# A change to a kernel

A Trainium2 kernel in Tile for eight cores. Each change is traced through the code before it is run; then its result is given, and at the end why.

## The inputs

From the reference program:

~~~python
kernel_name = 'mk_adj_resnorm_d2_adj_r2_710379'
~~~

The reference program's inputs, by name, type and shape, before any split over the cores:

~~~text
x: bfloat16 [4096, 128]
adj: bfloat16 [4096, 4096]
L0_gnn_x2: bfloat16 [4096, 128]
L0_gnn_eps1: bfloat16 [1]
L0_gnn_eps2: bfloat16 [1]
L0_gnn_W1: bfloat16 [3, 128, 128]
L0_gnn_b1: bfloat16 [3, 128]
L0_gnn_W2: bfloat16 [3, 128, 128]
L0_gnn_b2: bfloat16 [3, 128]
L0_gnn_Wm: bfloat16 [128, 256]
L0_gnn_bm: bfloat16 [128]
L1_gnn_W: bfloat16 [128, 128]
L1_gnn_b: bfloat16 [128]
~~~

## The kernel

This version passes the check below.

~~~python
import concourse.bass as bass
import concourse.tile as tile
from concourse import mybir
from concourse.masks import make_identity
BF = mybir.dt.bfloat16
F32 = mybir.dt.float32
ALU = mybir.AluOpType
ACT = mybir.ActivationFunctionType
NB = 4
GROUPS = [list(range(8))]
def input_shard_spec():
    return {}
def kernel(tc, ins, outs):
    nc = tc.nc
    adj, x, x2 = ins["adj"], ins["x"], ins["L0_gnn_x2"]
    out = outs[0]
    pid = nc.partition_id()
    adj_v = adj.rearrange("(a c r m e) (q k) -> r c e q m a k", a=4, c=2, r=8, m=32, e=2, q=4)
    x_v = [t.rearrange("(q c r m e) d -> q c m r (e d)", q=4, c=2, r=8, m=32, e=2) for t in (x, x2)]
    xo_v = x.rearrange("(q c r m e) d -> q r m c (e d)", q=4, c=2, r=8, m=32, e=2)
    out_v = out.rearrange("(q c r m e) d -> q c m r (e d)", q=4, c=2, r=8, m=32, e=2)
    with (
        tc.sbuf_pool(name="const", bufs=1) as cp,
        tc.sbuf_pool(name="nat", bufs=1) as npool,
        tc.sbuf_pool(name="work", bufs=3) as wp,
        tc.psum_pool(name="pacc", bufs=4) as pacc,
        tc.psum_pool(name="pmlp", bufs=2) as pmlp,
        tc.psum_pool(name="ptu", bufs=2) as ptu,
    ):
        adjT = cp.tile([128, 8, 2, NB, 128], F32, name="adjT")
        adjTb = adjT[:].bitcast(BF).rearrange("p r c b (i e) -> p r c b i e", e=2)
        xx = cp.tile([128, 2, 8, 2, 320], BF, name="xx")
        zall = [cp.tile([128, 8, 128], BF, name=f"zall{b}") for b in range(NB)]
        yall = [cp.tile([128, 8, 256], BF, name=f"yall{b}") for b in range(2)]
        w1n = cp.tile([96, 4, 128], BF, name="w1n")
        w2n = cp.tile([96, 4, 128], BF, name="w2n")
        wmn = cp.tile([128, 256], BF, name="wmn")
        wln = cp.tile([128, 128], BF, name="wln")
        brow = cp.tile([6, 128], BF, name="brow")
        bmrow = cp.tile([1, 256], BF, name="bmrow")
        blrow = cp.tile([1, 128], BF, name="blrow")
        epsb = cp.tile([128, 2], BF, name="epsb")
        xo = cp.tile([128, 4, 128], BF, name="xo")
        ident = cp.tile([128, 128], BF, name="ident")
        ones = cp.tile([128, 128], BF, name="ones")
        make_identity(nc, ident[:])
        nc.vector.memset(ones[:], 1.0)
        nc.vector.memset(xx[:, :, :, :, 31:32], 1.0)
        nc.vector.memset(xx[:, :, :, :, 288:289], 1.0)
        epsln = cp.tile([128, 1], F32, name="epsln")
        nc.vector.memset(epsln[:], 1e-5)
        def load_x(engs, h):
            for t in range(2):
                for q in range(4):
                    engs[(t * 4 + q) % len(engs)].dma_start(
                        xx[32 * q:32 * q + 32, t, :, h, 32:288], x_v[t][q, h])
        nats = {}
        def load_adj(engs, b, h0, h1):
            nat = npool.tile([128, 4, 512 * (h1 - h0)], BF, name=f"nat{b}_{h0}")
            for q in range(4):
                engs[q % len(engs)].dma_start(
                    nat[32 * q:32 * q + 32],
                    adj_v[bass.ds(pid, 1), b // 2, b % 2, q, :, :, 512 * h0:512 * h1].rearrange("o m a c -> (o m) a c"))
            nats[b, h0] = (nat, h1)
        def transpose_adj(b, h0):
            nat, h1 = nats[b, h0]
            src = nat[:].bitcast(F32).rearrange("p a (c k) -> p a c k", k=256)
            for h in range(h0, h1):
                for a in range(4):
                    nc.vector.transpose(adjT[:, :, h, b, 32 * a:32 * a + 32],
                                        src[:, a, h - h0, :].rearrange("p (r m) -> p r m", m=32))
        S, A, P = nc.sync, nc.scalar, nc.gpsimd
        load_adj([S, A], 0, 0, 1)
        load_x([S, A], 0)
        load_adj([S, A], 1, 0, 1)
        P.dma_start(w1n[:], ins["L0_gnn_W1"].rearrange("l o i -> (l o i)").rearrange("(p s i) -> p s i", p=96, s=4))
        P.dma_start(w2n[:], ins["L0_gnn_W2"].rearrange("l o i -> (l o i)").rearrange("(p s i) -> p s i", p=96, s=4))
        P.dma_start(wmn[:], ins["L0_gnn_Wm"][:, :])
        P.dma_start(wln[:], ins["L1_gnn_W"][:, :])
        P.dma_start(brow[0:3, :], ins["L0_gnn_b1"][:, :])
        P.dma_start(brow[3:6, :], ins["L0_gnn_b2"][:, :])
        P.dma_start(bmrow[:, 0:128], ins["L0_gnn_bm"][:].unsqueeze(0))
        P.dma_start(blrow[:], ins["L1_gnn_b"][:].unsqueeze(0))
        P.dma_start(epsb[:, 0:1], ins["L0_gnn_eps1"][:].unsqueeze(0).to_broadcast([128, 1]))
        P.dma_start(epsb[:, 1:2], ins["L0_gnn_eps2"][:].unsqueeze(0).to_broadcast([128, 1]))
        for q in range(4):
            P.dma_start(xo[32 * q:32 * q + 32].rearrange("m (c e) d -> m c (e d)", c=2),
                        xo_v[q, bass.ds(pid, 1)].rearrange("o m c k -> (o m) c k"))
        load_adj([S, A], 2, 0, 1)
        load_x([S, A], 1)
        load_adj([S, A], 0, 1, 2)
        load_adj([S, A], 1, 1, 2)
        load_adj([S, A], 2, 1, 2)
        load_adj([S, A], 3, 0, 2)
        with tc.collective(replica_groups=GROUPS, shared_outs=[t[:] for t in zall + yall], sems=6) as cc:
            w1T = cp.tile([128, 384], BF, name="w1T")
            w2T = cp.tile([128, 384], BF, name="w2T")
            wcat = cp.tile([128, 2, 256], BF, name="wcat")
            rx = cp.tile([128, 256], BF, name="rx")
            xoT = cp.tile([128, 4, 128], BF, name="xoT")
            bT = cp.tile([128, 6], F32, name="bT")
            bmT = cp.tile([128, 1], BF, name="bmT")
            wsum = cp.tile([128, 128], F32, name="wsum")
            blb = cp.tile([128, 128], F32, name="blb")
            for wn, wT in ((w1n, w1T), (w2n, w2T)):
                pw = pmlp.tile([128, 4, 96], BF, name="pw", tag="mlp")
                for s in range(4):
                    nc.tensor.transpose(pw[:, s, :], wn[:, s, :], ident[0:96, 0:96])
                nc.vector.tensor_copy(wT[:].rearrange("i (p s) -> i s p", s=4), pw[:])
            pw = pmlp.tile([128, 3, 128], BF, name="pw2", tag="mlp")
            nc.tensor.transpose(pw[:, 0, :], wmn[:, 0:128], ident[:])
            nc.tensor.transpose(pw[:, 1, :], wmn[:, 128:256], ident[:])
            nc.tensor.transpose(pw[:, 2, :], wln[:], ident[:])
            nc.vector.tensor_copy(wcat[:, :, 0:128], pw[:, 0:2, :])
            nc.vector.tensor_copy(rx[:, 128:256], pw[:, 2, :])
            nc.gpsimd.tensor_copy(rx[:, 0:128], ident[:])
            pw = pmlp.tile([128, 8], BF, name="pb", tag="mlp")
            nc.tensor.transpose(pw[:, 0:6], brow[:], ident[0:6, 0:6])
            nc.tensor.transpose(pw[:, 6:7], bmrow[:, 0:128], ident[0:1, 0:1])
            nc.vector.tensor_copy(bT[:], pw[:, 0:6])
            nc.vector.tensor_copy(bmT[:], pw[:, 6:7])
            pw = pmlp.tile([128, 4, 128], F32, name="pww", tag="mlp")
            nc.tensor.matmul(pw[:, 0, :], wmn[:, 0:128], rx[:, 128:256], start=True, stop=True)
            nc.tensor.matmul(pw[:, 1, :], wmn[:, 128:256], rx[:, 128:256], start=True, stop=True)
            nc.tensor.matmul(pw[:, 2, :], ones[:], rx[:, 128:256], start=True, stop=True)
            nc.tensor.matmul(pw[:, 3, :], ones[0:1, :], blrow[:], start=True, stop=True)
            nc.vector.tensor_copy(wcat[:, :, 128:256], pw[:, 0:2, :])
            nc.vector.tensor_copy(wsum[:], pw[:, 2, :])
            nc.vector.tensor_copy(blb[:], pw[:, 3, :])
            pw = pmlp.tile([1, 128], F32, name="pbm", tag="mlp")
            nc.tensor.matmul(pw[:], bmT[:], rx[:, 128:256], start=True, stop=True)
            nc.vector.tensor_copy(bmrow[:, 128:256], pw[:])
            eps2 = cp.tile([128, 2], F32, name="eps2")
            nc.vector.tensor_scalar_add(eps2[:], epsb[:], 2.0)
            pw = pmlp.tile([128, 4, 128], BF, name="pxo", tag="mlp")
            for b in range(4):
                nc.tensor.transpose(pw[:, b, :], xo[:, b, :], ident[:])
            nc.vector.tensor_copy(xoT[:], pw[:])
            z = cp.tile([128, NB, 128], BF, name="z")
            x1b = cp.tile([128, NB, 128], F32, name="x1b")
            y = cp.tile([128, NB, 128], BF, name="y")
            dcol = cp.tile([128, NB], F32, name="dcol")
            ndcol = cp.tile([128, NB], F32, name="ndcol")
            accs = {}
            def l0(b, h):
                if b not in accs:
                    accs[b] = pacc.tile([128, 2, 130], F32, name="acc", tag="acc")
                acc = accs[b]
                for r in range(8):
                    for e in range(2):
                        nc.tensor.matmul(acc[:, :, e:e + 129], adjTb[:, r, h, b, :, e],
                                         xx[:, :, r, h, 31 + 129 * e:160 + 129 * e],
                                         start=(h == 0 and r == 0 and e == 0), stop=(h == 1 and r == 7 and e == 1),
                                         skip_group_check=True)
            def mlp(b):
                acc = accs[b]
                h = wp.tile([128, 2, 128], BF, name="h")
                nc.scalar.activation(h[:, 0, :], acc[:, 0, 1:129], ACT.Copy, scale=eps2[:, 0:1])
                nc.vector.tensor_scalar_mul(h[:, 1, :], acc[:, 1, 1:129], eps2[:, 1:2])
                deg = wp.tile([128, 5], F32, name="deg")
                nc.vector.tensor_copy(deg[:, 4:5], acc[:, 1, 0:1])
                nc.vector.scalar_tensor_tensor(deg[:, 0:1], acc[:, 1, 129:130], 1.0, deg[:, 4:5], ALU.add, ALU.add)
                nc.vector.tensor_scalar(deg[:, 1:2], deg[:, 0:1], 1e-30, None, ALU.max)
                nc.scalar.activation(deg[:, 2:3], deg[:, 1:2], ACT.Sqrt)
                nc.vector.reciprocal(deg[:, 3:4], deg[:, 2:3])
                nc.vector.scalar_tensor_tensor(dcol[:, b:b + 1], deg[:, 0:1], 0.0, deg[:, 3:4], ALU.is_gt, ALU.mult)
                nc.vector.tensor_scalar_mul(ndcol[:, b:b + 1], dcol[:, b:b + 1], -1.0)
                tu = ptu.tile([128, 256], F32, name="tu", tag="tu")
                nc.tensor.matmul(tu[:], xoT[:, b, :], rx[:], start=True, stop=False)
                nc.tensor.matmul(tu[:], ones[0:1, :], bmrow[:], start=False, stop=False)
                pt = pmlp.tile([128, 2, 128], BF, name="pt", tag="mlp")
                nc.tensor.transpose(pt[:, 0, :], h[:, 0, :], ident[:])
                nc.tensor.transpose(pt[:, 1, :], h[:, 1, :], ident[:])
                hT = wp.tile([128, 2, 128], BF, name="hT")
                nc.vector.tensor_copy(hT[:], pt[:])
                for l in range(3):
                    pm = pmlp.tile([128, 2, 128], F32, name="pm", tag="mlp")
                    nc.tensor.matmul(pm[:, 0, :], w1T[:, l * 128:(l + 1) * 128], hT[:, 0, :], start=True, stop=True)
                    nc.tensor.matmul(pm[:, 1, :], w2T[:, l * 128:(l + 1) * 128], hT[:, 1, :], start=True, stop=True)
                    hT = wp.tile([128, 2, 128], BF, name="hT")
                    nc.scalar.activation(hT[:, 0, :], pm[:, 0, :], ACT.Relu, bias=bT[:, l:l + 1])
                    nc.vector.tensor_scalar(hT[:, 1, :], pm[:, 1, :], bT[:, 3 + l:4 + l], 0.0, ALU.add, ALU.max)
                nc.tensor.matmul(tu[:], hT[:, 0, :], wcat[:, 0, :], start=False, stop=False)
                nc.tensor.matmul(tu[:], hT[:, 1, :], wcat[:, 1, :], start=False, stop=True)
                st = wp.tile([128, 6], F32, name="st")
                nc.vector.bn_stats(st[:], tu[:, 0:128])
                mv = wp.tile([128, 2], F32, name="mv")
                nc.vector.bn_aggr(mv[:], st[:])
                sr = wp.tile([128, 3], F32, name="sr")
                nc.scalar.activation(sr[:, 0:1], mv[:, 1:2], ACT.Sqrt, bias=epsln[:])
                u = wp.tile([128, 128], F32, name="u")
                nc.vector.scalar_tensor_tensor(u[:], wsum[:], mv[:, 0:1], tu[:, 128:256], ALU.mult, ALU.subtract)
                nc.vector.reciprocal(sr[:, 1:2], sr[:, 0:1])
                nc.vector.tensor_scalar(z[:, b, :], u[:], sr[:, 1:2], ndcol[:, b:b + 1], ALU.mult, ALU.mult)
                x1 = wp.tile([128, 128], F32, name="x1")
                nc.vector.tensor_scalar(x1[:], tu[:, 0:128], mv[:, 0:1], sr[:, 1:2], ALU.subtract, ALU.mult)
                nc.gpsimd.tensor_add(x1b[:, b, :], x1[:], blb[:])
                inc = cc.remote_dma_broadcast_einops(zall[b][:], z[:, b, :], remote_sem=cc.sems[b], repeat="R p f -> S p R f")
                cc.wait_inc(cc.sems[b], inc, acquire=[zall[b][:]])
            pouts = {}
            def l1(b, q):
                if q not in pouts:
                    pouts[q] = pacc.tile([128, 128], F32, name="pout", tag="acc")
                    nc.tensor.matmul(pouts[q][:], ident[:], z[:, q, :], start=True, stop=False, skip_group_check=True)
                for r in range(8):
                    nc.tensor.matmul(pouts[q][:], adjTb[:, r, b // 2, q, :, b % 2], zall[b][:, r, :],
                                     start=False, stop=(b == NB - 1 and r == 7), skip_group_check=True)
            def final(q):
                t = wp.tile([128, 128], F32, name="t")
                nc.vector.scalar_tensor_tensor(t[:], pouts[q][:], dcol[:, q:q + 1], x1b[:, q, :], ALU.mult, ALU.add)
                st = wp.tile([128, 6], F32, name="st")
                nc.vector.bn_stats(st[:], t[:])
                mv = wp.tile([128, 2], F32, name="mv")
                nc.vector.bn_aggr(mv[:], st[:])
                sr = wp.tile([128, 3], F32, name="sr")
                nc.scalar.activation(sr[:, 0:1], mv[:, 1:2], ACT.Sqrt, bias=epsln[:])
                nc.vector.reciprocal(sr[:, 1:2], sr[:, 0:1])
                nc.vector.tensor_scalar(y[:, q, :], t[:], mv[:, 0:1], sr[:, 1:2], ALU.subtract, ALU.mult)
                if q % 2:
                    c = q // 2
                    inc = cc.remote_dma_broadcast_einops(yall[c][:], y[:, q - 1:q + 1, :].rearrange("p e d -> p (e d)"),
                                                         remote_sem=cc.sems[4 + c], repeat="R p f -> S p R f")
                    cc.wait_inc(cc.sems[4 + c], inc, acquire=[yall[c][:]])
                    for k in range(4):
                        [nc.sync, nc.scalar][k % 2].dma_start(out_v[k, c], yall[c][32 * k:32 * k + 32])
            transpose_adj(0, 0)
            l0(0, 0)
            transpose_adj(1, 0)
            l0(1, 0)
            transpose_adj(2, 0)
            l0(2, 0)
            transpose_adj(0, 1)
            l0(0, 1)
            transpose_adj(1, 1)
            mlp(0)
            l0(1, 1)
            transpose_adj(2, 1)
            mlp(1)
            l0(2, 1)
            transpose_adj(3, 0)
            mlp(2)
            l0(3, 0)
            l0(3, 1)
            mlp(3)
            for b in range(NB):
                for q in range(NB):
                    l1(b, q)
            for q in range(NB):
                final(q)
~~~

## The check

Each version is built for the chip and then run in the instruction-level simulator with its race detector on. The run must end, and the outputs must be finite and agree with the reference within bounds. A version can fail by a data race, a semaphore race, a deadlock, NaN or inf, wrong values, a read of memory that it has not written, or a refusal by the build. The simulator fills memory that was never written with NaN and refuses most reads of bytes that still belong to an earlier tile. Tile gives a tile its slot at its first write; tiles of one tag take their slots in the order in which the code first writes them, while other ready work may be reordered; a deadlock over slots is found when the kernel is built.

## Change 1, to the kernel above

~~~diff
--- before.py
+++ after.py
@@ -11,25 +11,27 @@
 def input_shard_spec():
     return {}
 def kernel(tc, ins, outs):
+    with tc.manual_schedule():
+        kernel_body(tc, ins, outs)
+def kernel_body(tc, ins, outs):
     nc = tc.nc
     adj, x, x2 = ins["adj"], ins["x"], ins["L0_gnn_x2"]
     out = outs[0]
-    pid = nc.partition_id()
-    adj_v = adj.rearrange("(a c r m e) (q k) -> r c e q m a k", a=4, c=2, r=8, m=32, e=2, q=4)
-    x_v = [t.rearrange("(q c r m e) d -> q c m r (e d)", q=4, c=2, r=8, m=32, e=2) for t in (x, x2)]
-    xo_v = x.rearrange("(q c r m e) d -> q r m c (e d)", q=4, c=2, r=8, m=32, e=2)
-    out_v = out.rearrange("(q c r m e) d -> q c m r (e d)", q=4, c=2, r=8, m=32, e=2)
+    S, A, P = nc.sync, nc.scalar, nc.gpsimd
+    adj_v = adj.rearrange("(o a m r e) (c q k) -> r o e c q m a k", o=2, a=4, m=32, r=8, e=2, c=2, q=4)
+    x_v = [t.rearrange("(c p j e) d -> c p j (e d)", c=2, p=128, j=8, e=2) for t in (x, x2)]
+    xo_v = x.rearrange("(c p r e) d -> r p c (e d)", c=2, p=128, r=8, e=2)
+    out_v = out.rearrange("(c p r e) d -> c p r (e d)", c=2, p=128, r=8, e=2)
     with (
         tc.sbuf_pool(name="const", bufs=1) as cp,
-        tc.sbuf_pool(name="nat", bufs=1) as npool,
         tc.sbuf_pool(name="work", bufs=3) as wp,
         tc.psum_pool(name="pacc", bufs=4) as pacc,
         tc.psum_pool(name="pmlp", bufs=2) as pmlp,
-        tc.psum_pool(name="ptu", bufs=2) as ptu,
+        tc.psum_pool(name="ptu", bufs=1) as ptu,
     ):
         adjT = cp.tile([128, 8, 2, NB, 128], F32, name="adjT")
         adjTb = adjT[:].bitcast(BF).rearrange("p r c b (i e) -> p r c b i e", e=2)
-        xx = cp.tile([128, 2, 8, 2, 320], BF, name="xx")
+        xx = cp.tile([128, 2, 2, 8, 320], BF, name="xx")
         zall = [cp.tile([128, 8, 128], BF, name=f"zall{b}") for b in range(NB)]
         yall = [cp.tile([128, 8, 256], BF, name=f"yall{b}") for b in range(2)]
         w1n = cp.tile([96, 4, 128], BF, name="w1n")
@@ -41,162 +43,192 @@
         blrow = cp.tile([1, 128], BF, name="blrow")
         epsb = cp.tile([128, 2], BF, name="epsb")
         xo = cp.tile([128, 4, 128], BF, name="xo")
+        wtmp = cp.tile([128, 1], F32, name="wtmp")
         ident = cp.tile([128, 128], BF, name="ident")
         ones = cp.tile([128, 128], BF, name="ones")
-        make_identity(nc, ident[:])
+        half = cp.tile([128, 1], F32, name="half")
+        epsln = cp.tile([128, 1], F32, name="epsln")
+        zero = cp.tile([128, 1], F32, name="zero")
+        nat = [[cp.tile([128, 4, 512], BF, name=f"nat{b}_{c}") for c in range(2)] for b in range(NB)]
+        tus = [ptu.tile([128, 2, 256], F32, name=f"tu{k}") for k in range(2)]
+        def load_x(eng, t, c, g):
+            eng.dma_start(xx[:, t, c, 4 * g:4 * g + 4, 32:288], x_v[t][c, :, 4 * g:4 * g + 4, :])
+        def load_adj(eng, pid, b, c, qs):
+            for q in qs:
+                eng.dma_start(
+                    nat[b][c][32 * q:32 * q + 32],
+                    adj_v[bass.ds(pid, 1), b // 2, b % 2, c, q].rearrange("o m a k -> (o m) a k"))
         nc.vector.memset(ones[:], 1.0)
         nc.vector.memset(xx[:, :, :, :, 31:32], 1.0)
         nc.vector.memset(xx[:, :, :, :, 288:289], 1.0)
-        epsln = cp.tile([128, 1], F32, name="epsln")
+        nc.vector.memset(half[:], 0.5)
         nc.vector.memset(epsln[:], 1e-5)
-        def load_x(engs, h):
-            for t in range(2):
-                for q in range(4):
-                    engs[(t * 4 + q) % len(engs)].dma_start(
-                        xx[32 * q:32 * q + 32, t, :, h, 32:288], x_v[t][q, h])
-        nats = {}
-        def load_adj(engs, b, h0, h1):
-            nat = npool.tile([128, 4, 512 * (h1 - h0)], BF, name=f"nat{b}_{h0}")
-            for q in range(4):
-                engs[q % len(engs)].dma_start(
-                    nat[32 * q:32 * q + 32],
-                    adj_v[bass.ds(pid, 1), b // 2, b % 2, q, :, :, 512 * h0:512 * h1].rearrange("o m a c -> (o m) a c"))
-            nats[b, h0] = (nat, h1)
-        def transpose_adj(b, h0):
-            nat, h1 = nats[b, h0]
-            src = nat[:].bitcast(F32).rearrange("p a (c k) -> p a c k", k=256)
-            for h in range(h0, h1):
-                for a in range(4):
-                    nc.vector.transpose(adjT[:, :, h, b, 32 * a:32 * a + 32],
-                                        src[:, a, h - h0, :].rearrange("p (r m) -> p r m", m=32))
-        S, A, P = nc.sync, nc.scalar, nc.gpsimd
-        load_adj([S, A], 0, 0, 1)
-        load_x([S, A], 0)
-        load_adj([S, A], 1, 0, 1)
+        nc.vector.memset(zero[:], 0.0)
+        load_x(S, 0, 0, 0)
+        pida = A.partition_id()
+        load_x(S, 1, 0, 0)
+        pids = S.partition_id()
+        pidp = P.partition_id()
+        load_adj(A, pida, 0, 0, (0, 1, 2, 3))
+        A.activation(wtmp[:], half[:], ACT.Sqrt)
+        load_x(S, 0, 0, 1)
+        load_x(S, 1, 0, 1)
+        load_adj(S, pids, 1, 0, (0, 1))
+        load_adj(P, pidp, 1, 0, (2, 3))
+        make_identity(nc, ident[:])
+        load_adj(S, pids, 2, 0, (0, 1))
+        load_adj(P, pidp, 2, 0, (2, 3))
+        load_adj(S, pids, 3, 0, (0, 1))
         P.dma_start(w1n[:], ins["L0_gnn_W1"].rearrange("l o i -> (l o i)").rearrange("(p s i) -> p s i", p=96, s=4))
         P.dma_start(w2n[:], ins["L0_gnn_W2"].rearrange("l o i -> (l o i)").rearrange("(p s i) -> p s i", p=96, s=4))
+        load_adj(P, pidp, 3, 0, (2, 3))
         P.dma_start(wmn[:], ins["L0_gnn_Wm"][:, :])
         P.dma_start(wln[:], ins["L1_gnn_W"][:, :])
         P.dma_start(brow[0:3, :], ins["L0_gnn_b1"][:, :])
         P.dma_start(brow[3:6, :], ins["L0_gnn_b2"][:, :])
+        P.dma_start(epsb[:, 0:1], ins["L0_gnn_eps1"][:].unsqueeze(0).to_broadcast([128, 1]))
+        P.dma_start(epsb[:, 1:2], ins["L0_gnn_eps2"][:].unsqueeze(0).to_broadcast([128, 1]))
         P.dma_start(bmrow[:, 0:128], ins["L0_gnn_bm"][:].unsqueeze(0))
         P.dma_start(blrow[:], ins["L1_gnn_b"][:].unsqueeze(0))
-        P.dma_start(epsb[:, 0:1], ins["L0_gnn_eps1"][:].unsqueeze(0).to_broadcast([128, 1]))
-        P.dma_start(epsb[:, 1:2], ins["L0_gnn_eps2"][:].unsqueeze(0).to_broadcast([128, 1]))
-        for q in range(4):
-            P.dma_start(xo[32 * q:32 * q + 32].rearrange("m (c e) d -> m c (e d)", c=2),
-                        xo_v[q, bass.ds(pid, 1)].rearrange("o m c k -> (o m) c k"))
-        load_adj([S, A], 2, 0, 1)
-        load_x([S, A], 1)
-        load_adj([S, A], 0, 1, 2)
-        load_adj([S, A], 1, 1, 2)
-        load_adj([S, A], 2, 1, 2)
-        load_adj([S, A], 3, 0, 2)
+        P.dma_start(xo[:].rearrange("p (c e) d -> p c (e d)", c=2),
+                    xo_v[bass.ds(pidp, 1)].rearrange("o p c k -> (o p) c k"))
+        load_x(S, 0, 1, 0)
+        load_x(S, 1, 1, 0)
+        load_adj(S, pids, 0, 1, (0, 1))
+        load_adj(P, pidp, 0, 1, (2, 3))
+        load_x(S, 0, 1, 1)
+        load_x(S, 1, 1, 1)
+        for b in range(1, NB):
+            load_adj(S, pids, b, 1, (0, 1))
+            load_adj(P, pidp, b, 1, (2, 3))
         with tc.collective(replica_groups=GROUPS, shared_outs=[t[:] for t in zall + yall], sems=6) as cc:
             w1T = cp.tile([128, 384], BF, name="w1T")
             w2T = cp.tile([128, 384], BF, name="w2T")
             wcat = cp.tile([128, 2, 256], BF, name="wcat")
             rx = cp.tile([128, 256], BF, name="rx")
+            wlc = cp.tile([128, 128], BF, name="wlc")
+            wmean = cp.tile([128, 2], F32, name="wmean")
             xoT = cp.tile([128, 4, 128], BF, name="xoT")
             bT = cp.tile([128, 6], F32, name="bT")
             bmT = cp.tile([128, 1], BF, name="bmT")
-            wsum = cp.tile([128, 128], F32, name="wsum")
             blb = cp.tile([128, 128], F32, name="blb")
-            for wn, wT in ((w1n, w1T), (w2n, w2T)):
-                pw = pmlp.tile([128, 4, 96], BF, name="pw", tag="mlp")
-                for s in range(4):
-                    nc.tensor.transpose(pw[:, s, :], wn[:, s, :], ident[0:96, 0:96])
-                nc.vector.tensor_copy(wT[:].rearrange("i (p s) -> i s p", s=4), pw[:])
-            pw = pmlp.tile([128, 3, 128], BF, name="pw2", tag="mlp")
-            nc.tensor.transpose(pw[:, 0, :], wmn[:, 0:128], ident[:])
-            nc.tensor.transpose(pw[:, 1, :], wmn[:, 128:256], ident[:])
-            nc.tensor.transpose(pw[:, 2, :], wln[:], ident[:])
-            nc.vector.tensor_copy(wcat[:, :, 0:128], pw[:, 0:2, :])
-            nc.vector.tensor_copy(rx[:, 128:256], pw[:, 2, :])
-            nc.gpsimd.tensor_copy(rx[:, 0:128], ident[:])
-            pw = pmlp.tile([128, 8], BF, name="pb", tag="mlp")
-            nc.tensor.transpose(pw[:, 0:6], brow[:], ident[0:6, 0:6])
-            nc.tensor.transpose(pw[:, 6:7], bmrow[:, 0:128], ident[0:1, 0:1])
-            nc.vector.tensor_copy(bT[:], pw[:, 0:6])
-            nc.vector.tensor_copy(bmT[:], pw[:, 6:7])
-            pw = pmlp.tile([128, 4, 128], F32, name="pww", tag="mlp")
-            nc.tensor.matmul(pw[:, 0, :], wmn[:, 0:128], rx[:, 128:256], start=True, stop=True)
-            nc.tensor.matmul(pw[:, 1, :], wmn[:, 128:256], rx[:, 128:256], start=True, stop=True)
-            nc.tensor.matmul(pw[:, 2, :], ones[:], rx[:, 128:256], start=True, stop=True)
-            nc.tensor.matmul(pw[:, 3, :], ones[0:1, :], blrow[:], start=True, stop=True)
-            nc.vector.tensor_copy(wcat[:, :, 128:256], pw[:, 0:2, :])
-            nc.vector.tensor_copy(wsum[:], pw[:, 2, :])
-            nc.vector.tensor_copy(blb[:], pw[:, 3, :])
-            pw = pmlp.tile([1, 128], F32, name="pbm", tag="mlp")
-            nc.tensor.matmul(pw[:], bmT[:], rx[:, 128:256], start=True, stop=True)
-            nc.vector.tensor_copy(bmrow[:, 128:256], pw[:])
             eps2 = cp.tile([128, 2], F32, name="eps2")
-            nc.vector.tensor_scalar_add(eps2[:], epsb[:], 2.0)
-            pw = pmlp.tile([128, 4, 128], BF, name="pxo", tag="mlp")
-            for b in range(4):
-                nc.tensor.transpose(pw[:, b, :], xo[:, b, :], ident[:])
-            nc.vector.tensor_copy(xoT[:], pw[:])
             z = cp.tile([128, NB, 128], BF, name="z")
             x1b = cp.tile([128, NB, 128], F32, name="x1b")
             y = cp.tile([128, NB, 128], BF, name="y")
             dcol = cp.tile([128, NB], F32, name="dcol")
-            ndcol = cp.tile([128, NB], F32, name="ndcol")
             accs = {}
-            def l0(b, h):
+            def warmup(n):
+                pd = pmlp.tile([128, 128], F32, name="pd", tag="mlp")
+                for _ in range(n):
+                    nc.tensor.matmul(pd[:], ones[:], ones[:], start=True, stop=True)
+            def transpose_adj(b, c):
+                src = nat[b][c][:].bitcast(F32).rearrange("p a (m j) -> p a j m", j=8)
+                dst = adjT[:, :, c, b, :].rearrange("p j (a m) -> p a j m", a=4)
+                for g in range(2):
+                    for a in range(4):
+                        nc.vector.transpose(dst[:, a, 4 * g:4 * g + 4], src[:, a, 4 * g:4 * g + 4])
+            def l0(b, c, js):
                 if b not in accs:
                     accs[b] = pacc.tile([128, 2, 130], F32, name="acc", tag="acc")
                 acc = accs[b]
-                for r in range(8):
+                for j in js:
                     for e in range(2):
-                        nc.tensor.matmul(acc[:, :, e:e + 129], adjTb[:, r, h, b, :, e],
-                                         xx[:, :, r, h, 31 + 129 * e:160 + 129 * e],
-                                         start=(h == 0 and r == 0 and e == 0), stop=(h == 1 and r == 7 and e == 1),
+                        nc.tensor.matmul(acc[:, :, e:e + 129], adjTb[:, j, c, b, :, e],
+                                         xx[:, :, c, j, 31 + 129 * e:160 + 129 * e],
+                                         start=(c == 0 and j == 0 and e == 0), stop=(c == 1 and j == 7 and e == 1),
                                          skip_group_check=True)
+            def weights1():
+                for wn, wT in ((w1n, w1T), (w2n, w2T)):
+                    pw = pmlp.tile([128, 4, 96], BF, name="pw", tag="mlp")
+                    for s in range(4):
+                        nc.tensor.transpose(pw[:, s, :], wn[:, s, :], ident[0:96, 0:96])
+                    A.copy(wT[:].rearrange("i (p s) -> i s p", s=4), pw[:])
+            def weights2():
+                nc.vector.tensor_reduce(wmean[:, 0:1], wln[:], mybir.AxisListType.X, ALU.add)
+                nc.vector.tensor_scalar_mul(wmean[:, 1:2], wmean[:, 0:1], 1.0 / 128)
+                nc.vector.tensor_scalar(wlc[:], wln[:], wmean[:, 1:2], None, ALU.subtract)
+                nc.vector.tensor_scalar_add(eps2[:], epsb[:], 2.0)
+                pw = pmlp.tile([128, 3, 128], BF, name="pw2", tag="mlp")
+                nc.tensor.transpose(pw[:, 0, :], wmn[:, 0:128], ident[:])
+                nc.tensor.transpose(pw[:, 1, :], wmn[:, 128:256], ident[:])
+                nc.tensor.transpose(pw[:, 2, :], wlc[:], ident[:])
+                pw2 = pmlp.tile([128, 8], BF, name="pb", tag="mlp")
+                nc.tensor.transpose(pw2[:, 0:6], brow[:], ident[0:6, 0:6])
+                nc.tensor.transpose(pw2[:, 6:7], bmrow[:, 0:128], ident[0:1, 0:1])
+                A.copy(rx[:, 128:256], pw[:, 2, :])
+                A.copy(wcat[:, :, 0:128], pw[:, 0:2, :])
+                A.copy(bmT[:], pw2[:, 6:7])
+                A.copy(bT[:], pw2[:, 0:6])
+                P.tensor_copy(rx[:, 0:128], ident[:])
+            def weights3():
+                pw = pmlp.tile([128, 4, 128], F32, name="pww", tag="mlp")
+                nc.tensor.matmul(pw[:, 0, :], wmn[:, 0:128], rx[:, 128:256], start=True, stop=True)
+                nc.tensor.matmul(pw[:, 1, :], wmn[:, 128:256], rx[:, 128:256], start=True, stop=True)
+                nc.tensor.matmul(pw[:, 2, :], ones[0:1, :], blrow[:], start=True, stop=True)
+                nc.tensor.matmul(pw[0:1, 3, :], bmT[:], rx[:, 128:256], start=True, stop=True)
+                A.copy(bmrow[:, 128:256], pw[0:1, 3, :])
+                A.copy(wcat[:, :, 128:256], pw[:, 0:2, :])
+                A.copy(blb[:], pw[:, 2, :])
+                pw = pmlp.tile([128, 4, 128], BF, name="pxo", tag="mlp")
+                for b in range(4):
+                    nc.tensor.transpose(pw[:, b, :], xo[:, b, :], ident[:])
+                A.copy(xoT[:], pw[:])
+            def prefill():
+                for b in range(4):
+                    tu = tus[b // 2]
+                    nc.tensor.matmul(tu[:, b % 2, :], xoT[:, b, :], rx[:], start=(b % 2 == 0), stop=False,
+                                     skip_group_check=True)
+                    nc.tensor.matmul(tu[:, b % 2, :], ones[0:1, :], bmrow[:], start=False, stop=False,
+                                     skip_group_check=True)
+            def rsqrt(dst, src, eps):
+                A.activation(dst, src, ACT.Sqrt, bias=eps)
+                nc.vector.reciprocal(dst, dst)
             def mlp(b):
                 acc = accs[b]
+                tu = tus[b // 2][:, b % 2, :]
                 h = wp.tile([128, 2, 128], BF, name="h")
-                nc.scalar.activation(h[:, 0, :], acc[:, 0, 1:129], ACT.Copy, scale=eps2[:, 0:1])
-                nc.vector.tensor_scalar_mul(h[:, 1, :], acc[:, 1, 1:129], eps2[:, 1:2])
-                deg = wp.tile([128, 5], F32, name="deg")
-                nc.vector.tensor_copy(deg[:, 4:5], acc[:, 1, 0:1])
-                nc.vector.scalar_tensor_tensor(deg[:, 0:1], acc[:, 1, 129:130], 1.0, deg[:, 4:5], ALU.add, ALU.add)
-                nc.vector.tensor_scalar(deg[:, 1:2], deg[:, 0:1], 1e-30, None, ALU.max)
-                nc.scalar.activation(deg[:, 2:3], deg[:, 1:2], ACT.Sqrt)
-                nc.vector.reciprocal(deg[:, 3:4], deg[:, 2:3])
-                nc.vector.scalar_tensor_tensor(dcol[:, b:b + 1], deg[:, 0:1], 0.0, deg[:, 3:4], ALU.is_gt, ALU.mult)
-                nc.vector.tensor_scalar_mul(ndcol[:, b:b + 1], dcol[:, b:b + 1], -1.0)
-                tu = ptu.tile([128, 256], F32, name="tu", tag="tu")
-                nc.tensor.matmul(tu[:], xoT[:, b, :], rx[:], start=True, stop=False)
-                nc.tensor.matmul(tu[:], ones[0:1, :], bmrow[:], start=False, stop=False)
+                A.activation(h[:, 0, :], acc[:, 0, 1:129], ACT.Copy, scale=eps2[:, 0:1])
+                A.activation(h[:, 1, :], acc[:, 1, 1:129], ACT.Copy, scale=eps2[:, 1:2])
+                yield
                 pt = pmlp.tile([128, 2, 128], BF, name="pt", tag="mlp")
                 nc.tensor.transpose(pt[:, 0, :], h[:, 0, :], ident[:])
                 nc.tensor.transpose(pt[:, 1, :], h[:, 1, :], ident[:])
                 hT = wp.tile([128, 2, 128], BF, name="hT")
-                nc.vector.tensor_copy(hT[:], pt[:])
+                A.copy(hT[:], pt[:])
+                deg = wp.tile([128, 4], F32, name="deg")
+                A.activation(deg[:, 0:2], acc[:, 0, 0:130:129], ACT.Identity, bias=half[:])
+                P.tensor_scalar(deg[:, 2:3], deg[:, 0:1], deg[:, 1:2], 1e-30, ALU.add, ALU.max)
+                rsqrt(deg[:, 3:4], deg[:, 2:3], zero[:])
+                P.tensor_scalar(dcol[:, b:b + 1], deg[:, 2:3], 1e-30, deg[:, 3:4], ALU.is_gt, ALU.mult)
+                yield
                 for l in range(3):
                     pm = pmlp.tile([128, 2, 128], F32, name="pm", tag="mlp")
                     nc.tensor.matmul(pm[:, 0, :], w1T[:, l * 128:(l + 1) * 128], hT[:, 0, :], start=True, stop=True)
                     nc.tensor.matmul(pm[:, 1, :], w2T[:, l * 128:(l + 1) * 128], hT[:, 1, :], start=True, stop=True)
                     hT = wp.tile([128, 2, 128], BF, name="hT")
-                    nc.scalar.activation(hT[:, 0, :], pm[:, 0, :], ACT.Relu, bias=bT[:, l:l + 1])
-                    nc.vector.tensor_scalar(hT[:, 1, :], pm[:, 1, :], bT[:, 3 + l:4 + l], 0.0, ALU.add, ALU.max)
-                nc.tensor.matmul(tu[:], hT[:, 0, :], wcat[:, 0, :], start=False, stop=False)
-                nc.tensor.matmul(tu[:], hT[:, 1, :], wcat[:, 1, :], start=False, stop=True)
+                    A.activation(hT[:, 0, :], pm[:, 0, :], ACT.Relu, bias=bT[:, l:l + 1])
+                    if b == 3:
+                        nc.vector.tensor_scalar(hT[:, 1, :], pm[:, 1, :], bT[:, 3 + l:4 + l], 0.0, ALU.add, ALU.max)
+                    else:
+                        A.activation(hT[:, 1, :], pm[:, 1, :], ACT.Relu, bias=bT[:, 3 + l:4 + l])
+                    yield
+                nc.tensor.matmul(tu, hT[:, 0, :], wcat[:, 0, :], start=False, stop=False, skip_group_check=True)
+                nc.tensor.matmul(tu, hT[:, 1, :], wcat[:, 1, :], start=False, stop=True, skip_group_check=True)
                 st = wp.tile([128, 6], F32, name="st")
                 nc.vector.bn_stats(st[:], tu[:, 0:128])
                 mv = wp.tile([128, 2], F32, name="mv")
                 nc.vector.bn_aggr(mv[:], st[:])
                 sr = wp.tile([128, 3], F32, name="sr")
-                nc.scalar.activation(sr[:, 0:1], mv[:, 1:2], ACT.Sqrt, bias=epsln[:])
-                u = wp.tile([128, 128], F32, name="u")
-                nc.vector.scalar_tensor_tensor(u[:], wsum[:], mv[:, 0:1], tu[:, 128:256], ALU.mult, ALU.subtract)
-                nc.vector.reciprocal(sr[:, 1:2], sr[:, 0:1])
-                nc.vector.tensor_scalar(z[:, b, :], u[:], sr[:, 1:2], ndcol[:, b:b + 1], ALU.mult, ALU.mult)
-                x1 = wp.tile([128, 128], F32, name="x1")
-                nc.vector.tensor_scalar(x1[:], tu[:, 0:128], mv[:, 0:1], sr[:, 1:2], ALU.subtract, ALU.mult)
-                nc.gpsimd.tensor_add(x1b[:, b, :], x1[:], blb[:])
+                rsqrt(sr[:, 0:1], mv[:, 1:2], epsln[:])
+                nc.vector.tensor_scalar(z[:, b, :], tu[:, 128:256], sr[:, 0:1], dcol[:, b:b + 1], ALU.mult, ALU.mult)
                 inc = cc.remote_dma_broadcast_einops(zall[b][:], z[:, b, :], remote_sem=cc.sems[b], repeat="R p f -> S p R f")
                 cc.wait_inc(cc.sems[b], inc, acquire=[zall[b][:]])
+                P.tensor_scalar(sr[:, 1:2], mv[:, 0:1], sr[:, 0:1], -1.0, ALU.mult, ALU.mult)
+                x1 = wp.tile([128, 128], F32, name="x1")
+                A.activation(x1[:], tu[:, 0:128], ACT.Identity, scale=sr[:, 0:1], bias=sr[:, 1:2])
+                P.tensor_add(x1b[:, b, :], x1[:], blb[:])
+                yield
             pouts = {}
             def l1(b, q):
                 if q not in pouts:
@@ -213,37 +245,57 @@
                 mv = wp.tile([128, 2], F32, name="mv")
                 nc.vector.bn_aggr(mv[:], st[:])
                 sr = wp.tile([128, 3], F32, name="sr")
-                nc.scalar.activation(sr[:, 0:1], mv[:, 1:2], ACT.Sqrt, bias=epsln[:])
-                nc.vector.reciprocal(sr[:, 1:2], sr[:, 0:1])
-                nc.vector.tensor_scalar(y[:, q, :], t[:], mv[:, 0:1], sr[:, 1:2], ALU.subtract, ALU.mult)
+                rsqrt(sr[:, 0:1], mv[:, 1:2], epsln[:])
+                P.tensor_scalar(sr[:, 1:2], mv[:, 0:1], sr[:, 0:1], -1.0, ALU.mult, ALU.mult)
+                A.activation(y[:, q, :], t[:], ACT.Identity, scale=sr[:, 0:1], bias=sr[:, 1:2])
                 if q % 2:
                     c = q // 2
                     inc = cc.remote_dma_broadcast_einops(yall[c][:], y[:, q - 1:q + 1, :].rearrange("p e d -> p (e d)"),
                                                          remote_sem=cc.sems[4 + c], repeat="R p f -> S p R f")
                     cc.wait_inc(cc.sems[4 + c], inc, acquire=[yall[c][:]])
-                    for k in range(4):
-                        [nc.sync, nc.scalar][k % 2].dma_start(out_v[k, c], yall[c][32 * k:32 * k + 32])
+                    S.dma_start(out_v[c], yall[c][:])
+            def run(steps, *gens):
+                for s in steps:
+                    s()
+                    for g in gens:
+                        next(g, None)
+            warmup(40)
             transpose_adj(0, 0)
-            l0(0, 0)
+            l0(0, 0, range(8))
             transpose_adj(1, 0)
-            l0(1, 0)
+            l0(1, 0, range(8))
             transpose_adj(2, 0)
-            l0(2, 0)
+            l0(2, 0, range(8))
+            weights1()
+            transpose_adj(3, 0)
+            weights2()
+            l0(3, 0, range(8))
+            weights3()
             transpose_adj(0, 1)
-            l0(0, 1)
-            transpose_adj(1, 1)
-            mlp(0)
-            l0(1, 1)
-            transpose_adj(2, 1)
-            mlp(1)
-            l0(2, 1)
-            transpose_adj(3, 0)
-            mlp(2)
-            l0(3, 0)
-            l0(3, 1)
-            mlp(3)
-            for b in range(NB):
-                for q in range(NB):
+            l0(0, 1, range(4))
+            prefill()
+            l0(0, 1, range(4, 8))
+            m = [mlp(b) for b in range(NB)]
+            next(m[0])
+            for b in (1, 2, 3):
+                transpose_adj(b, 1)
+                for k in range(4):
+                    l0(b, 1, (2 * k, 2 * k + 1))
+                    if b > 1:
+                        next(m[b - 2], None)
+                    next(m[b - 1], None)
+                next(m[b])
+                for g in m[b - 1:b]:
+                    next(g, None)
+            for q in range(4):
+                l1(0, q)
+                next(m[2], None)
+                next(m[3], None)
+            next(m[3], None)
+            for b in (1, 2):
+                for q in range(4):
                     l1(b, q)
-            for q in range(NB):
+                    next(m[3], None)
+            for q in range(4):
+                l1(3, q)
                 final(q)
~~~

### Trace

1. The hunks, in order.
- `kernel` wraps `kernel_body` in `tc.manual_schedule()`; the views `adj_v`, `x_v`, `xo_v`, `out_v` get a new node order.
- Pools: `nat` becomes eight `const` tiles; `ptu` goes to bufs=1 with two named tiles `tu0`, `tu1`; `xx` becomes [128, t, c, j, 320].
- New constants `wtmp`, `half`, `zero`; the loads are spread over S, A and P with a partition id for each queue.
- Weights: `wlc` (centred) replaces `wsum`; `warmup`, `weights1..3`, `prefill` and `rsqrt` are new.
- `mlp` becomes a generator with six yields; `ndcol` and `u` go; the degree comes from `acc[:, 0, 0:130:129]`.
- `final` normalises on A and P and stores with one DMA per half.
- The main sequence interleaves `l0`, `mlp` steps, `l1` and `final`. `l1` itself is unchanged.

2. Node order. Row = o·2048 + a·512 + m·16 + 2r + e, so with i = 32a+m the local row i of block b = 2o+e is node o·2048 + 16i + 2r + e. Does the column side agree? `nat` partition 32q+m holds k in 0..511; as F32 the pair index is m'·8+j. The 32×32 block transpose puts m' on partition 32q+m', so partition p, slot j, half e is column c·2048 + 16p + 2j + e. `x_v` with `(c p j e)` gives the same node. First trip (b=0, c=0, a=0, g=0) writes `adjT[:, 0:4, 0, 0, 0:32]`; last (3, 1, 3, 1) writes `[:, 4:8, 1, 3, 96:128]`. `adjTb[:, r, b // 2, q, :, b % 2]` pairs with core r's z of block b, which is that node. `out_v` and `xo_v` use the same formula. The layouts agree.

3. Space. `nat` is 8 × 4096 bytes = 32 KiB per partition, `adjT` 32 KiB, `xx` 20 KiB, `zall` and `yall` 16 KiB; far below the roughly 208 KiB the Trainium skill's SBUF page gives as usable. PSUM: 4 `acc` + 2 `mlp` + `tu0` + `tu1` = 8 banks, exactly all.

4. Shared `tu` bank. `tus[k]` is 2·256·4 = 2048 bytes, one bank. For b=0, `start=(b % 2 == 0)` clears the bits of the bank and writes columns 0..255; the bias row adds. For b=1, start is False over columns 256..511, whose bits are clear, so the product overwrites. The Trainium skill's PSUM page names this idiom: first flag only on the first matmul in the bank, disjoint columns. Later `hT` products add. b=2 and 3 repeat this in `tu1`. The numbers hold.

5. Algebra. `wlc` subtracts each output row's mean of `wln`, so x·wlc = x·W − mean·sum(W), and `z = tu·rstd·dcol` replaces the old double negation. `wmean` is F32, so the reduction is not low precision. For the degree, columns 0 and 129 hold the even and odd counts from the columns of `xx` set to 1.0 (31 and 288); 0.5 is added to each, giving the old +1. The t=0 ones are set by the same memsets. It matches.

6. Operands. P touches only `deg`, `mv`, `sr`, `dcol`, `x1`, `blb`, `ident`: all SBUF. PSUM readers are A and vector. `A.copy(bmrow[:, 128:256], pw[0:1, 3, :])` is partition 0 to partition 0. No DMA names PSUM. Nothing illegal shows.

7. Generator steps. The yields fall after h (1), after deg (2), after layers 0, 1, 2 (3, 4, 5) and at the end (6). `z[:, b, :]` is written only in step 6.
- `next(m[0])` is m0 step 1. In b=1, k=0..3 run m0 steps 2, 3, 4, 5; then m1 step 1; then `for g in m[b - 1:b]` gives m0 step 6. z0 is written.
- b=2: m1 steps 2..5, m2 step 1, m1 step 6. z1 is written.
- b=3: m2 steps 2..5, m3 step 1, m2 step 6. z2 is written.

m3 stands at step 1 when the `l1(0, q)` loop begins.

8. Slots of `acc`. Does pout3 arrive before acc3 is free? acc3's last readers are in m3 step 2 (`deg[:, 0:2]`), which runs after `l1(0, 0)`. pout3's first write is in `l1(0, 3)`, after m3 steps 2, 3 and 4. Its slot can be freed by instructions already issued, so there is no cycle.

9. What does `l1(0, q)` read on creating `pouts[q]`? `nc.tensor.matmul(pouts[q][:], ident[:], z[:, q, :], start=True, ...)`.
- q=0: z0, written by m0 step 6. Then m3 step 2.
- q=1: z1, written. Then m3 step 3.
- q=2: z2, written. Then m3 step 4.
- q=3: z3. m3 has finished only step 4. After this call comes step 5, and only the separate `next(m[3], None)` after the loop runs step 6, where `nc.vector.tensor_scalar(z[:, b, :], ...)` writes z3.

So the identity matmul for q=3 is issued before the only write of `z[:, 3, :]`.

10. Could something order the write first? Dependencies follow the order in which the code issues instructions; the later write of z3 becomes a write after a read and waits for the matmul. A search for another writer of `z` finds none: no memset, no DMA. In the passing code all four `mlp` calls precede the first `l1`, so the read was good there. `z` is its own `const` tile, already given its slot by the z0 write, so the bytes are fresh and not another tile's.

11. Consequence. The fill for unwritten memory is NaN, so the matmul puts NaN in all of `pouts[3]`. Later `l1(1..3, 3)` calls add to it and `final(3)` would carry it through `t`, `bn_stats` and `y[:, 3, :]` into `yall[1]` and `out`. The read is ordered against the later write, so it is not a race.

12. Remaining places. With `pmlp` bufs=2, `weights2` holds two tiles at once and both are drained by A copies before `weights3` writes a new one. The waits on `cc.sems[b]` and `cc.sems[4 + c]` keep one semaphore per broadcast.

13. Weighing. The layout, bank sharing, centring and slots hold. The one fault is certain on any schedule that respects the recorded order: `l1(0, 3)` consumes z3 before m3's step 6. It is a read of never-written bytes, and as the fill is NaN rather than a refusal, the forecast is that NaN is what is met, starting at the product into `pouts[3]`; a report naming the unwritten read itself is the nearest alternative.

Verdict before the run: it produces NaN or inf (chance of passing: 4 in 100).

### Result

The version read memory that it had not written, or went out of bounds.

~~~text
concourse.bass_interp.WorkerFailure: Worker process crashed during simulation: 1 (exit code 1), 2 (exit code 1), 3 (exit code 1), 4 (exit code 1), 5 (exit code 1), 6 (exit code 1), 7 (exit code 1)
Worker 1 raised RuntimeError: Attempt to read data for sbuf tensor z_226 (id: 48) accessed memory that's uninitialized
(The other workers' errors are in this exception's `raised`, and on stderr.)
~~~

## Trying a fix

Step 9 found this fault: the tensor `z_226` that worker 1 reports as uninitialized is `z`, read by the identity matmul of `l1(0, 3)` before step 6 of `m[3]` writes it. The product must be issued after that write; adding it in `l1(1, q)` keeps the interleaving.

~~~diff
--- before.py
+++ after.py
@@ -234,8 +234,9 @@
                 if q not in pouts:
                     pouts[q] = pacc.tile([128, 128], F32, name="pout", tag="acc")
-                    nc.tensor.matmul(pouts[q][:], ident[:], z[:, q, :], start=True, stop=False, skip_group_check=True)
+                if b == 1:
+                    nc.tensor.matmul(pouts[q][:], ident[:], z[:, q, :], start=False, stop=False, skip_group_check=True)
                 for r in range(8):
                     nc.tensor.matmul(pouts[q][:], adjTb[:, r, b // 2, q, :, b % 2], zall[b][:, r, :],
-                                     start=False, stop=(b == NB - 1 and r == 7), skip_group_check=True)
+                                     start=(b == 0 and r == 0), stop=(b == NB - 1 and r == 7), skip_group_check=True)
             def final(q):
                 t = wp.tile([128, 128], F32, name="t")
~~~

The first adjacency product now opens each `pouts[q]` bank over all 128 columns, and the identity product adds later. The separate `next(m[3], None)` writes z3 before `l1(1, 0)`. Only the order of the sum changes; slots and banks stay as they were. The remaining risk is a race or wrong value in the many rewritten lines that the early stop hid, which leaves passing likely but not certain. Chance of passing: 82 in 100.

The patched version passed the check.

The run confirms that the unwritten read is gone and that the outputs, with the rewritten layout, banks and slots, agree with the reference under the check; it was not run on a chip. The patch cures the fault: z3 is written before `l1(1, 3)` reads it and no term is dropped. The interleaving stays whole. Products for z0 to z2 also move to `l1(1, q)`, which only z3 needed. The moved identity product and the moved start flag were not tested apart.

## Why change 1 failed

The rule comes from the check: a read of memory that the version has not written can fail it, and the run refused that read, so the identity product for block 3 was never formed. Before the change all four `mlp` calls stood ahead of the first `l1`, so every slice of `z` was written first. A chip would be harmed too: by the code, block 3 would add stale bytes instead of its own z (not run).

The trace in hindsight. Step 9 decided it, and the cause is right. The predicted way of failing was not: step 13's "as the fill is NaN rather than a refusal" is false, since the run stopped with a refusal of the uninitialised `z`. Step 11's "so the matmul puts NaN in all of `pouts[3]`" is false for the same reason: the read was refused, and its NaN path was not reached. Step 6's "P touches only `deg`, `mv`, `sr`, `dcol`, `x1`, `blb`, `ident`" is false: P also writes `rx` and `x1b`, both SBUF, so its conclusion stands. The pass of the patched version bears out z3 and supports steps 2, 4 and 8 on the layout, the shared `tu` bank and the slots under the check.

To carry over. When a straight sequence is cut into generator steps interleaved with its consumers, count the steps run before each consumer's first read, and check that the step holding the write of that slice is among them.
